# A change to a kernel

A Trainium2 kernel in Tile. Each change is traced through the code before it is run; then its result is given, and at the end why.

## The inputs

From the reference program:

~~~python
kernel_name = 'mk_macaron_d2_jaxref_r8_47e290'
~~~

The reference program's inputs, by name, type and shape:

~~~text
L0_attn_x: float32 [2, 1024, 128]
L0_attn_W_qkv: float32 [384, 128]
L0_attn_b_qkv: float32 [384]
L0_ffn_Win: float32 [128, 64]
L0_ffn_bin_: float32 [64]
L0_ffn_W1: float32 [64, 16]
L0_ffn_b1: float32 [64, 16]
L0_ffn_W2: float32 [64, 16]
L0_ffn_b2: float32 [64]
L0_ffn_Wout: float32 [64, 128]
L0_ffn_bout: float32 [128]
L1_attn_Wi_f: float32 [772, 128]
L1_attn_conv_w_f: float32 [512, 1, 4]
L1_attn_conv_b_f: float32 [512]
L1_attn_dt_bias_f: float32 [4]
L1_attn_A_log_f: float32 [4]
L1_attn_D_f: float32 [4]
L1_attn_norm_w_f: float32 [256]
L1_attn_Wo_f: float32 [128, 256]
L1_attn_Wi_b: float32 [772, 128]
L1_attn_conv_w_b: float32 [512, 1, 4]
L1_attn_conv_b_b: float32 [512]
L1_attn_dt_bias_b: float32 [4]
L1_attn_A_log_b: float32 [4]
L1_attn_D_b: float32 [4]
L1_attn_norm_w_b: float32 [256]
L1_attn_Wo_b: float32 [128, 256]
L1_ffn_gate_w: float32 [8, 128]
L1_ffn_w1: float32 [8, 128, 448]
L1_ffn_w2: float32 [8, 448, 128]
L1_ffn_w3: float32 [8, 128, 448]
~~~

## The kernel

This version passes the check below. Parts that the changes do not touch are left out, as marked.

~~~python
import math
from contextlib import ExitStack
from functools import partial
from itertools import chain
import numpy as np
import concourse.bass as bass
import concourse.tile as tile
from concourse import mybir
F32 = mybir.dt.float32
F32R = mybir.dt.float32r
I32 = mybir.dt.int32
AF = mybir.ActivationFunctionType
ALU = mybir.AluOpType
AX = mybir.AxisListType
PSUM = bass.MemoryType.PSUM
DRAM = bass.MemoryType.DRAM
B, T, D = 2, 1024, 128
NB = T // 128
E, CAP = 8, 320
NSLOT = E * CAP
FBS = (128, 128, 128, 64)
YB = 107
HOT = (6, 7)
WARM = 0
LOP = "PP"
KSE = "VAPP"
CHAIN = 3
NACT = 6
JORD = (4, 0, 5, 1, 6, 2, 7, 3)
EPS = 1e-5
SCALE = 1.0 / math.sqrt(8.0)
BOUND = 40.0
LG = "11"
RD = "11"
YF = "00"
YA = "00"
HP = "00"
AHEAD, CVP, LB, LC, SIDE0, SIDE = 1, 1, 1, 2, 4, 1
BUFS = dict(**{"as": 2}, raw=2, yg=3, rd=3, L=2, cth=1, xdt=2, xde=2, zs=2, ym=3, H=2, yT=2, xb=2, Gm=2, avs=1, o=2, mxq=1, sh=1, shh=1, shl=1)
SLOTS = (dict(xT="0", xn="1", cc="237"), dict(xT="4", xn="5", cc="689", r="68", sg="9", P="012374"))
E0 = dict(M="012345")
G1 = dict(A="6", B="7")
E1 = dict(M=("234567", "234567", "23567"))
L0 = dict(C="0", Q="1", T="1", R="2", Z="2", Y="3")
L1 = dict(C="4", Q="5", T="5", R="6", Z="6", Y="7")
H0 = dict(A="1")
H1 = dict(A="5")
P1 = dict(A="7")
F0 = dict(M="0123456")
F1 = dict(M=("01234567", "01234567", "01234567", "012345"), O="67")
def _bc(ap, shape):
    return ap.broadcast_to(shape)
class Net:
    def __init__(self, ctx, tc, I, out, stages=6):
        self.tc, self.nc, self.I, self.out, self.stages = tc, tc.nc, I, out, stages
        ec = ctx.enter_context
        pool = lambda st, name, **k: st.enter_context(tc.tile_pool(name=name, bufs=1, reuse_waits="tile", **k))
        self.cst = ec(tc.tile_pool(name="cst", bufs=1))
        self.sm = ec(tc.tile_pool(name="sm", bufs=2))
        self.dr = ec(tc.tile_pool(name="dr", bufs=1, space=DRAM))
        self.wp = pool(ctx, "wp")
        k4 = pool(ctx, "k4")
        A = ExitStack()
        self.big = pool(A, "att")
        with ExitStack() as S:
            self.ps, self.k4 = pool(S, "psA", space=PSUM), pool(S, "k4A")
            self.phase((dict(t="0123456789abc"),) * 2, False, A="012", B="34567")
            self.setup()
            self.run(self.ffn0(0, weights=self.ffnw))
            if stages > 1:
                self.attw()
                self.run(self.qkv(0))
            else:
                self.run(self.ffn0(1))
        self.k4 = k4
        if stages > 1:
            self.md = self.big2 = pool(A, "att2")
            with ExitStack() as S:
                self.ps = pool(S, "psB", space=PSUM)
                self.phase((dict(t="0123456"),) * 2, True, A="0", B="0")
                self.prep(0, 0)
                self.guard(0)
                self.attn(0, chain(self.clear(), self.ffn0(1), self.qkv(1)))
                self.prep(1, 0)
                self.guard(1)
                self.attn(1, self.early())
        A.close()
        P = ExitStack()
        self.ps = pool(P, "psC", space=PSUM)
        self.phase(SLOTS, False)
        self.big, self.mw, self.md = pool(ctx, "rest"), pool(ctx, "mw"), pool(ctx, "mdB")
        if stages > 3:
            self.moew()
        self.lnact = True
        pre = self.moe_pre if stages > 3 else None
        if stages > 2:
            self.go(1, G1, self.ffn0(1, pre))
        if stages > 3:
            self.go(0, E0, self.moe(0))
        if stages > 4:
            self.mambaw()
            self.go(1, E1, self.moe(1))
            self.banks[2:] = L0, L1
            self.go(0, H0, self.prelude(0))
            self.banks[1] = H1
            post = (lambda b, hot: [self.moe_pre(b, h, hot, True) for h in range(2)]) if stages > 5 else lambda b, hot: []
            self.mamba(0, [self.prelude(1)])
            self.banks[0] = H0
            self.mamba(1, post(0, ()))
            if stages > 5:
                self.go(1, P1, chain(*post(1, HOT)))
        elif stages > 3:
            self.go(0, {}, self.gather(0))
            self.go(1, E1, chain(self.moe(1), self.gather(1)))
        for b, f in enumerate((F0, F1)):
            if stages > 5:
                self.go(b, f, self.moe(b, HOT if b else ()))
                if b == 0:
                    self.go(b, f, self.gather(b))
            self.go(b, f, self.store(b))
        P.close()
    def go(self, b, banks, gen):
        self.banks[b] = banks
        for _ in gen:
            pass
    def store(self, b):
        for i in range(NB):
            self.nc.sync.dma_start(self.out[b, i * 128 : (i + 1) * 128, :], self.x[b][:, i, :])
            yield 0.2
    def early(self):
        if self.stages > 2:
            yield from self.ffn0(0, self.moe_pre if self.stages > 3 else None)
    def phase(self, slots, shadow, **banks):
        self.slots, self.shadow, self.banks, self.turn = slots, shadow, [banks, banks, {}, {}], {}
        self.wide = slots is SLOTS
        self.lnact = False
    @staticmethod
    def run(gen):
        for _ in gen:
            pass
    def pt(self, b, role, shape, name):
        q = self.banks[b].get(role) or self.banks[b]["M"]
        if not isinstance(q, str):
            q = q[min(self.step // 2, len(q) - 1)]
        k = self.turn[q] = self.turn.get(q, -1) + 1
        return self.ps.tile(shape, F32, name=name, tag="p" + q[k % len(q)], bufs=1)
    def t4(self, b, shape, name, role="t", dt=F32):
        q = self.slots[b].get(role) or self.slots[b]["t"]
        k = self.turn["s" + q] = self.turn.get("s" + q, -1) + 1
        c = q[k % len(q)]
        return (self.md if c in "789" and self.wide else self.k4).tile(shape, dt, name=name, tag="s" + c, bufs=1)
    def t1(self, b, shape, name, tag, dt=F32):
        return self.md.tile(shape, dt, name=name, tag=f"{tag}{b}", bufs=BUFS[tag])
    def ts(self, shape, name, b=0, dt=F32):
        n = math.prod(shape[1:])
        tag, bufs = ("ts1", 8) if n == 1 else ("ts16", 10) if n <= 16 else ("ts", 12)
        return self.sm.tile(shape, dt, name=name, tag=f"{tag}{b}", bufs=bufs)
    def ctile(self, name, shape, dt=F32):
        return self.cst.tile(shape, dt, name=name, tag=name)
    def cload(self, name, q=None, pool=None):
        ap = self.I[name]
        t = (pool or self.cst).tile(list(ap.shape), F32, name="c_" + name, tag="c_" + name)
        (q or self.nc.sync).dma_start(t, ap)
        return t
    def setup(self):
        nc, I = self.nc, self.I
        self.x, self.rt, self.lnout, self.lnh, self.ms, self.xc, self.cnt, self.sc, self.hot = [], {}, {}, {}, {}, {}, {}, {}, {}
        for b in range(B):
            self.x.append(self.ctile(f"x{b}", [128, NB, D]))
        self.loadx(0)
        self.fpk = self.wp.tile([128, 4, D], F32, name="fpk", tag="W2")
# ... lines 172 to 195 left out
        self.Xd = [self.dr.tile([NSLOT, D], F32, name=f"Xd{b}", tag=f"Xd{b}") for b in range(B)]
        self.vwd = self.dr.tile([len(HOT) * 2 * NB, 128], F32, name="vwd", tag="vwd")
        self.Yd = [self.dr.tile([NSLOT, D], F32, name=f"Yd{b}", tag=f"Yd{b}") for b in range(B)]
        self.gate = self.cload("gate", nc.scalar)
    def loadx(self, b):
        for h in range(2):
            rows = self.I["x"][b, h * 512 : (h + 1) * 512].rearrange("(i p) d -> p i d", p=128)
            self.nc.sync.dma_start(self.x[b][:, h * 4 : h * 4 + 4, :], rows)
    def warm(self):
        nc = self.nc
        z = self.t4(0, [128, 512], "z", dt=mybir.dt.bfloat16)
        nc.vector.memset(z, 0.0)
        for _ in range(WARM):
            nc.tensor.matmul(self.pt(0, "B", [128, 512], "pw"), z[:, 0:128], z, start=True, stop=True)
    def ffnw(self):
# ... lines 211 to 215 left out
        self.V = self.wp.tile([128, 8, D], F32, name="V", tag="W4")
# ... lines 217 to 231 left out
    def clear(self):
        nc = self.nc
        zz = self.t4(0, [128, 1024], "zz")
        nc.gpsimd.memset(zz, 0.0)
        for b in range(B):
            v = self.Xd[b].rearrange("(p r) d -> p (r d)", p=128)
            for s in range(0, 2560, 512):
                nc.sync.dma_start(v[:, s : s + 512], zz[:, 0:512])
            yield 1.0
    def mambaw(self):
        nc, I = self.nc, self.I
        self.wz = self.wp.tile([128, 512], F32, name="wz", tag="W2")
        nc.sync.dma_start(self.wz, I["wz"])
        nc.gpsimd.tensor_scalar(self.wz, self.wz, 0.5, 0.0, ALU.mult, ALU.add)
        self.wx = self.wp.tile([128, 2, 4, 128], F32, name="wx", tag="W4")
# ... lines 247 to 257 left out
        hb = self.mw.tile([128, 2, 8], F32, name="hb", tag="hb")
        nc.sync.dma_start(hb, I["headp"].partition_broadcast(128))
        self.dtb = hb[:, 0, :]
        self.Abc = self.mw.tile([128, 8], F32, name="Abc", tag="Abc")
# ... lines 262 to 264 left out
        self.Dg = self.mw.tile([128, 4, 128], F32, name="Dg", tag="Dg")
        for j in range(4):
            nc.gpsimd.tensor_scalar(self.Dg[:, j, :], self.ident, dc[:, j : j + 1], 0.0, ALU.mult, ALU.add)
        kr = self.mw.tile([128, 256], F32R, name="kr", tag="kr")
        kc = self.t1(1, [128, 256], "kc", "xdt")
        nc.sync.dma_start(kc, I["kmask"])
        nc.vector.tensor_copy(kr, kc)
        self.Kr = (kr[:, 0:128], kr[:, 128:256])
    def ln(self, b, h, half=False):
        nc = self.nc
        x = self.x[b]
        if self.lnh.get(b) is None:
            small = lambda name, w, n: self.sm.tile([128, NB] + w, F32, name=name, tag=f"{name}{b}", bufs=n)
            self.lnh[b] = small("st", [6], 2), small("mv", [2], 2), small("ve", [], 2), small("rs", [], 2), small("nm", [], 2)
            xT = None if half else self.t4(b, [128, T], "xT", "xT")
            self.lnout[b] = self.t4(b, [128, NB, D], "xn", "xn"), xT
            st, mv, ve, rs, nm = self.lnh[b]
        else:
            st, mv, ve, rs, nm = self.lnh[b]
            self.lnh[b] = None
        xn, xT = self.lnout[b]
        q = slice(h * 4, h * 4 + 4)
        for i in range(h * 4, h * 4 + 4):
            nc.vector.bn_stats(st[:, i, :], x[:, i, :])
            nc.vector.bn_aggr(mv[:, i, :], st[:, i, :])
        nc.vector.tensor_scalar(ve[:, q], mv[:, q, 1], EPS, None, ALU.add)
        nc.gpsimd.tensor_tensor(rs[:, q], ve[:, q], self.nhalf[:, q], ALU.pow)
        nc.vector.scalar_tensor_tensor(nm[:, q], mv[:, q, 0], -1.0, rs[:, q], ALU.mult, ALU.mult)
        for i in range(h * 4, h * 4 + 4):
            if not self.shadow and (i % 2 or self.lnact):
                nc.scalar.activation(xn[:, i, :], x[:, i, :], AF.Identity, bias=nm[:, i : i + 1], scale=rs[:, i : i + 1])
            else:
                nc.vector.tensor_scalar(xn[:, i, :], x[:, i, :], rs[:, i : i + 1], nm[:, i : i + 1], ALU.mult, ALU.add)
        yield 2.0
        pt = self.pt(b, "A", [128, 512], "pt")
        for i in range(4):
            nc.tensor.transpose(pt[:, i * 128 : (i + 1) * 128], xn[:, h * 4 + i, :], self.ident)
        if half:
            xT = self.lnout[b, h] = self.t1(b, [128, 512], "xTh", "L") if self.wide else self.t4(b, [128, 512], "xTh")
        else:
            xT = self.lnout[b, h] = xT[:, h * 512 : (h + 1) * 512]
        (nc.scalar.copy if h == 0 and not self.shadow else nc.vector.tensor_copy)(xT, pt)
        yield 1.0
    def proj(self, b, w, xT, n):
        ps = self.pt(b, "B", [128, 512], "proj")
        self.nc.tensor.matmul(ps, w, xT[:, n * 512 : (n + 1) * 512], start=True, stop=True)
        return ps
    def ffn0(self, b, then=None, weights=None):
        nc = self.nc
        for n in range(2):
            yield from self.ln(b, n)
        if weights:
            weights()
        fb = self.fbias[1 if self.shadow else 0]
        for n in range(2):
            xs = self.x[b][:, n * 4 : n * 4 + 4, :]
            nc.gpsimd.tensor_tensor(xs, xs, _bc(fb.unsqueeze(1), [128, 4, D]), ALU.add)
        xn, xT = self.lnout[b]
        x = self.x[b].rearrange("p i d -> p (i d)")
        for n in range(2):
            ps = self.proj(b, self.win2, xT, n)
            sg = self.t4(b, [128, 2, 512], "sg", "sg")
            s2 = sg[:, 0]
# ... lines 328 to 341 left out
            else:
# ... lines 343 to 345 left out
                def outs(r, w, last=False):
                    for i in range(4):
                        q = slice(i * 128, (i + 1) * 128)
                        nc.tensor.matmul(po[:, i, :], r[:, q], w, start=first[0], stop=last and i == 3)
                        first[0] = False
                for k, j in enumerate(JORD):
# ... lines 352 to 359 left out
                    if j < 8 - CHAIN:
                        outs(rj, self.V[:, j, :])
                    elif g is None:
                        g = sg[:, 1]
                        nc.vector.tensor_scalar(g, rj, self.w2c[:, j : j + 1], None, ALU.mult)
# ... lines 365 to 370 left out
            if then:
                yield from then(b, n)
    def attw(self):
        nc = self.nc
        self.wqkv = self.cload("wqkv", nc.scalar, self.big)
        self.bqk = self.cload("bqk", nc.scalar, self.big)
        self.bv = self.big.tile([128, D], F32, name="bv", tag="bv")
        nc.scalar.dma_start(self.bv, self.I["bv"].partition_broadcast(128))
        self.cs = self.cload("rope", nc.sync, self.big)
        qk = self.big.tile([128, 3, T], F32R, name="qk", tag="qk")
# ... lines 381 to 384 left out
        self.vaug = [self.big.tile([128, NB, 168], F32, name=f"va{b}", tag=f"va{b}") for b in range(B)]
# ... lines 386 to 388 left out
        self.shift = [self.dr.tile([32, T], F32, name=f"shift{b}", tag=f"shift{b}") for b in range(B)]
# ... lines 390 to 393 left out
    def flag(self):
# ... lines 395 to 409 left out
        fl = self.sm.tile([1, 1], I32, name="fl", tag="fl", bufs=1)
        nc.vector.tensor_scalar(fl, bm, (BOUND / (SCALE * (D + 1))) ** 2, None, ALU.is_gt)
        self.rv = nc.values_load(fl[0:1, 0:1], min_val=0, max_val=1)
    def qkv(self, b):
        nc = self.nc
        for n in range(2):
            yield from self.ln(b, n)
        xn, xT = self.lnout[b]
        hl = [[self.big.tile([128, T], F32R, name="hl", tag="hl", bufs=8) for _ in range(2)] for _ in range(2)]
        for n in range(2):
            sl = slice(n * 512, (n + 1) * 512)
            for t in (1, 0):
                hi, lo = hl[t]
                r = self.t4(b, [128, 2, 512], "r01")
                for c in range(2):
                    pp = self.proj(b, self.wqkv[:, 2 * t + c, :], xT, n)
                    nc.vector.scalar_tensor_tensor(
                        r[:, c], pp, self.bqk[:, 2 * t + c : 2 * t + c + 1], self.cs[:, c, sl], ALU.add, ALU.mult
# ... lines 428 to 438 left out
        for n in range(2):
            pv = self.pt(b, "B", [128, 4, D], "pv")
            for i in range(4):
                q = n * 4 + i
                nc.tensor.matmul(pv[:, i, :], xT[:, q * 128 : (q + 1) * 128], self.wqkv[:, 4, :], start=True, stop=True)
                nc.vector.tensor_add(
                    va[:, q, 0:144].rearrange("p (h c) -> p h c", c=9)[:, :, 0:8],
# ... lines 446 to 449 left out
    def guard(self, b):
        nc, tc = self.nc, self.tc
        with tc.If(self.rv > 0):
            if True:
                q, k = (self.t4(b, [128, T], "rot") for _ in range(2))
                for r, (hi, lo) in zip((q, k), self.split[b]):
                    nc.vector.tensor_add(r, hi, lo)
                mxq = self.t1(b, [128, 16, NB], "mxq", "mxq")
                qm = self.t4(b, [128, T], "qm")
                for h in range(16):
                    nc.vector.tensor_scalar(qm, q, self.headm[:, h : h + 1], None, ALU.mult)
                    for i in range(NB):
                        mh = self.ts([128, 2], "mh")
                        for n in range(2):
# ... lines 464 to 474 left out
                for h in range(16):
                    for t, s in enumerate((shh, shl)):
                        nc.sync.dma_start(
                            self.shift[b][2 * h + t, :].rearrange("(i q) -> i q", q=128),
                            s.bitcast(F32)[h * NB : (h + 1) * NB, :],
                        )
    def prep(self, b, hg):
# ... lines 482 to 489 left out
        kS = self.big2.tile([128, 4, T], F32R, name="kS", tag="kS", bufs=2)
# ... lines 491 to 498 left out
    def shifts(self, b, hg):
        self.nc.sync.dma_start(self.ready[0].bitcast(F32)[96:104, :], self.shift[b][hg * 8 : hg * 8 + 8, :])
        return self.ready
    def attn(self, b, side):
        nc, tc = self.nc, self.tc
        va = self.vaug[b]
        S = {0: self.shifts(b, 0)}
        U = [(hg, n, kb) for hg in range(4) for n in range(2) for kb in range(NB)]
        P, av = {}, {}
        def scores(u):
            hg, n, kb = U[u]
            qS, kS = S[hg]
            P[u] = self.big2.tile([128, 4, 512], F32, name="P", tag="P", bufs=2)
            for pr in range(2):
                sc = self.ps.tile([128, 2, 512], F32, name="sc", tag="p2", bufs=3)
# ... lines 514 to 522 left out
        def values(u):
            hg, n, kb = U[u]
            if kb == 0:
                av[hg, n] = self.ps.tile([128, 512], F32, name="av", tag="av", bufs=1)
            p = P.pop(u)
            for h in range(4):
                c0 = (hg * 4 + h) * 9
                nc.tensor.matmul(
# ... lines 531 to 533 left out
                    start=(kb == 0),
                    stop=(kb == NB - 1),
                    tile_position=(0, h * 32),
                )
# ... lines 538 to 541 left out
        def finish(u):
            hg, n, kb = U[u]
            avs = av.pop((hg, n))
            pT = self.ps.tile([128, 2, 512], F32, name="pT", tag="p2", bufs=3)
# ... lines 546 to 548 left out
            rin = self.sm.tile([128, 4, 4, 1], F32, name="rin", tag="rin", bufs=2)
# ... lines 550 to 555 left out
        with tc.manual_schedule(engines={mybir.EngineType.PE, mybir.EngineType.Activation}):
            for u in range(len(U) + 2):
                if u < len(U):
                    hg, n, kb = U[u]
                    if n == 0 and kb == 2 and hg < 3:
                        self.prep(b, hg + 1)
                        S[hg + 1] = self.shifts(b, hg + 1)
                    scores(u)
                if 0 <= u - 1 < len(U):
                    values(u - 1)
                if u >= 2 and U[u - 2][2] == NB - 1:
                    finish(u - 2)
        with tc.high_priority(offset=tc.cur_priority - p0):
            self.run(side)
    def moew(self):
        nc = self.nc
        self.w13h, self.w13l = [], []
        self.w2 = self.big.tile([128, E, 4, D], F32, name="w2", tag="w2")
# ... lines 574 to 576 left out
        for e in range(E):
            t = self.big.tile([128, 2, 896], F32R, name="w13", tag=f"w13{e}")
            h, l = t[:, 0], t[:, 1]
            for k, c0 in enumerate(range(0, 896, 256)):
                c1 = min(c0 + 256, 896)
                raw = self.t1(1, [128, c1 - c0], "raw", ("xdt", "xde", "zs")[(4 * e + k) % 3])
                nc.sync.dma_start(raw, self.I["w13"][:, e, c0:c1])
                hk, lk = h[:, c0:c1], l[:, c0:c1]
# ... lines 585 to 589 left out
                else:
# ... lines 591 to 593 left out
                    nc.vector.tensor_sub(lk, raw, hk.bitcast(F32))
            self.w13h.append(h), self.w13l.append(l)
    def route(self, b, h, hot):
        lim = float(hot[0] * CAP if hot else NSLOT)
        nc = self.nc
        xT = self.lnout[b, h]
        sh3 = [128, 4, E]
        pl = self.pt(b, "A", sh3, "pl")
        for i in range(4):
            nc.tensor.matmul(pl[:, i, :], xT[:, i * 128 : (i + 1) * 128], self.gate, start=True, stop=True)
        st = lambda name, shape=sh3, dt=F32: self.ts(shape, name, b, dt)
        mx = st("lmx", [128, 4, 1])
        nc.vector.tensor_reduce(mx, pl, AX.X, ALU.max)
# ... lines 607 to 616 left out
        desc = self.desc.rearrange("p (i e) -> p i e", e=E)
        ohs, ms = [], []
        cur = p
        for k in range(2):
# ... lines 621 to 628 left out
            nc.vector.tensor_tensor(oh, eq, _bc(mm, sh3), ALU.is_equal)
            ohs.append(oh), ms.append(m)
            if k == 0:
                cur = st("p2")
                nc.vector.scalar_tensor_tensor(cur, oh, -2.0, p, ALU.mult, ALU.add)
        small = lambda name, w, dt=F32, n=1: self.sm.tile([128] + w, dt, name=name, tag=f"{name}{b}", bufs=n)
        if h == 0:
            self.rt[b] = small("ix", [2, NB], I32), small("ixg", [2, NB], I32), small("wk", [2, NB])
            self.hot[b] = small("dk", [2, NB]), small("mk", [2, NB])
            self.cnt[b] = small("cnt", [E, 4])
        ix, ixg, wk = self.rt[b]
        M = st("M", [128, E, 4])
# ... lines 641 to 668 left out
        nc.vector.tensor_copy(ixg[:, :, q], dg)
        if hot:
            dk, mk = self.hot[b]
            nc.gpsimd.tensor_copy(dk[:, :, q], d)
            for k in range(2):
                nc.gpsimd.tensor_scalar(mk[:, k, q], ms[k].rearrange("p i o -> p (i o)"), 0.5, 0.0, ALU.mult, ALU.add)
            dw = st("dw", [128, 2, 4])
        else:
# ... lines 677 to 679 left out
        for k in range(2):
            nc.vector.tensor_mul(wk[:, k, q], d[:, k], ms[k].rearrange("p i o -> p (i o)"))
        yield 1.0
    def onehot(self, b, hot):
        nc = self.nc
        dk, mk = self.hot[b]
        vw = self.ts([128, len(hot), 2, NB], "vw", b)
        for n, e in enumerate(hot):
            a = self.ts([128, 2, NB], "hota", b)
            nc.vector.tensor_scalar(a, dk, float(e * CAP), None, ALU.is_ge)
            nc.vector.scalar_tensor_tensor(a, dk, float((e + 1) * CAP), a, ALU.is_lt, ALU.mult)
            for c, m in enumerate((dk, mk)):
                t = self.ts([128, 2, NB], "hott", b)
                nc.vector.tensor_mul(t, a, m)
                nc.vector.tensor_add(vw[:, n, c, :], t[:, 0], t[:, 1])
        w = len(hot) * 2 * NB
        pv = self.pt(b, "M", [w, 128], "pvw")
        nc.tensor.transpose(pv, vw.rearrange("p n c i -> p (n c i)"), self.ident)
        row = self.t1(b, [w, 128], "vwT", "yT")
        nc.vector.tensor_copy(row, pv)
        nc.sync.dma_start(self.vwd, row)
        rows = self.vwd.rearrange("(n c h i) t -> n c h (i t)", n=len(hot), c=2, h=2)
        P = self.P = {e: [self.t4(b, [YB, T], "P", "P") for _ in range(3)] for e in hot}
        loads = [(n, h) for n in range(len(hot)) for h in range(2)]
        vu = {}
        def load(n, h):
            vu[n, h] = [self.t1(0, [YB, 512], "vb", tag) for tag in ("rd", "L")]
            for c, t in enumerate(vu[n, h]):
                nc.sync.dma_start(t, rows[n, c, h].partition_broadcast(YB))
        load(*loads[0])
        yield
        for k, (n, h) in enumerate(loads):
            v, u = vu[n, h]
            if k + 1 < len(loads):
                load(*loads[k + 1])
            for j in range(3):
                o = P[hot[n]][j][:, h * 512 : (h + 1) * 512]
                ins = nc.vector.tensor_scalar(o, v, self.slot[:YB, n, j : j + 1], None, ALU.is_equal)
                self.tc.keep_in_program_order(ins)
                nc.gpsimd.tensor_mul(o, o, u)
                yield
    def moe_pre(self, b, h, hot=(), full=False):
        nc, tc = self.nc, self.tc
        yield from self.ln(b, h, not full)
        yield from self.route(b, h, hot)
        xn = self.lnout[b][0]
        ix = self.rt[b][0]
        if h == 0:
            self.sc[b] = []
        for i in range(h * 4, h * 4 + 4):
            for k in range(2):
                ins = nc.gpsimd.indirect_dma_start(
                    out=self.Xd[b],
                    out_offset=bass.IndirectOffsetOnAxis(ap=ix[:, k, i : i + 1], axis=0),
                    in_=xn[:, i, :],
                    in_offset=None,
                    bounds_check=NSLOT - 1,
                    oob_is_err=False,
                )
                for q in self.sc[b]:
                    tc.declare_no_dep(ins.ins, q.ins, reason="the rows of a scatter are disjoint")
                self.sc[b].append(ins)
            yield 2.2
    def moe(self, b, hot=()):
        nc = self.nc
        xs, gs = {}, {}
        def mm(ps, e, c0, n=128):
            w = slice(c0, c0 + n)
            wh, wl, (xh, xl) = self.w13h[e], self.w13l[e], xs[e]
            nc.tensor.matmul(ps, wh[:, w], xh, start=True, stop=False)
            nc.tensor.matmul(ps, wh[:, w], xl, start=False, stop=False)
            nc.tensor.matmul(ps, wl[:, w], xh, start=False, stop=True)
        def gated(th, u, p1, p3):
            nc.scalar.activation(th, p1, AF.Tanh)
            nc.vector.scalar_tensor_tensor(u, th, 1.0, p3, ALU.add, ALU.mult)
            nc.vector.tensor_mul(u, u, p1)
        def block(e, f):
            p1, p3 = self.pt(b, "M", [128, CAP], "ph1"), self.pt(b, "M", [128, CAP], "ph3")
            mm(p1, e, (0, 128, 512)[f])
            mm(p3, e, (256, 384, 640)[f])
            u = self.t1(b, [128, CAP], "u", ("xdt", "xde", "zs")[f])
            gated(self.t1(b, [128, CAP], "th", "ym"), u, p1, p3)
            gs.setdefault(e, []).append(u)
        def tail(e):
            p = self.pt(b, "M", [128, CAP], "pht")
            mm(p, e, 768)
            th = self.t1(b, [128, CAP], "th", "ym")
            if e % 2 == 0:
                gs["t"] = self.t1(b, [128, CAP], "u", "H")
            u = gs["t"]
            gs[e].append(u)
            r, q = slice(64 * (e % 2), 64 * (e % 2) + 64), slice(64 - 64 * (e % 2), 128 - 64 * (e % 2))
            gated(th[r], u[r], p[r], p[q])
        self.step = 0
        self.xload(b, 0, xs)
        side = self.onehot(b, hot) if hot else iter(())
        for e in range(E):
            self.step = e
            block(e, 0)
            if e != 1:
                next(side, None)
            yield 1.4
            if e > 0:
                self.yout(b, e - 1, gs, hot)
            if hot and e == hot[0]:
                yield from self.gather(b)
            if e < E - 1:
                self.xload(b, e + 1, xs)
            yield 2.0
            for f in (1, 2):
                block(e, f)
                if e > 0:
                    next(side, None)
                yield 1.4
            tail(e)
            yield 0.7
        self.yout(b, E - 1, gs, hot)
        if hot:
            for h in range(2):
                xs = self.x[b][:, h * 4 : h * 4 + 4, :]
                nc.vector.tensor_add(xs, xs, self.acc[h])
        yield 4.0
    def gather(self, b, blocks=range(NB)):
        nc = self.nc
        Yd = self.Yd[b]
        ix, ixg, wk = self.rt[b]
        for i in blocks:
            for k in range(2):
                yg = self.t1(b, [128, D], "yg", "yg")
                nc.gpsimd.indirect_dma_start(
                    out=yg,
                    out_offset=None,
                    in_=Yd,
                    in_offset=bass.IndirectOffsetOnAxis(ap=ixg[:, k, i : i + 1], axis=0),
                    bounds_check=NSLOT - 1,
                    oob_is_err=False,
                )
                xi = self.x[b][:, i, :]
                nc.vector.scalar_tensor_tensor(xi, yg, wk[:, k, i : i + 1], xi, ALU.mult, ALU.add)
            yield 2.2
    def xload(self, b, e, xs):
# ... lines 821 to 834 left out
        xs[e] = xh, xl
    def yout(self, b, e, gs, hot=()):
        nc = self.nc
        Yd = self.Yd[b]
        py = self.pt(b, "X", [YB, 3, D], "py")
# ... lines 840 to 854 left out
        nc.scalar.copy(y, py)
        if e in hot:
            if e == hot[0]:
                self.acc = [self.pt(b, "O", [128, 4, D], "acc") for _ in range(2)]
            for h in range(2):
                for i in range(4):
                    for j in range(3):
                        q = h * 512 + i * 128
                        nc.tensor.matmul(
                            self.acc[h][:, i, :],
                            self.P[e][j][:, q : q + 128],
                            y[:, j, :],
                            start=(e == hot[0] and i + j == 0),
                            stop=(e == hot[-1] and i == 3 and j == 2),
                        )
            return
# ... lines 871 to 873 left out
    def conv(self, d, qt, xT):
        nc = self.nc
        W = T // 4
        cc = self.t4(d, [128, 4, W], "cc", "cc")
        t0 = qt * W
        edge = qt == (0 if d == 0 else 3)
        w0, wn = (t0, W) if edge else (t0 - 3 if d == 0 else t0, W + 3)
        o0 = t0 - w0
        for j in range(4):
            ps = self.pt(2 + d, "C", [128, wn], "pcv")
            nc.tensor.matmul(ps, self.wx[:, d, j, :], xT[:, w0 : w0 + wn], start=True, stop=True)
            c = cc[:, j, :]
            cw = self.convw[:, d, j]
            nc.scalar.activation(c, ps[:, o0 : o0 + W], AF.Identity, bias=self.convb[:, d, j], scale=cw[:, 3:4])
            for k in range(3):
                s = 3 - k
                if not edge:
                    o, i_ = c, ps[:, 3 - s : 3 - s + W] if d == 0 else ps[:, s : s + W]
                elif d == 0:
                    o, i_ = c[:, s:], ps[:, : W - s]
                else:
                    o, i_ = c[:, : W - s], ps[:, s:W]
                nc.vector.scalar_tensor_tensor(o, i_, cw[:, k : k + 1], o, ALU.mult, ALU.add)
            if j % 2:
                th = self.t1(d, [128, 2, W], "cth", "rd")
                c = cc[:, j - 1 : j + 1, :]
                nc.scalar.activation(th, c, AF.Tanh)
                nc.vector.scalar_tensor_tensor(c, th, 1.0, c, ALU.add, ALU.mult)
        return cc
    def steps(self, b, n):
        nc, sm = self.nc, self.sm
        xT = self.lnout[b][1]
        sh = [128, NB, 8]
        mt = lambda name, shape, dt=F32: sm.tile(shape, dt, name=name, tag=f"{name}{b}", bufs=1)
        if self.ms.get(b) is None:
            self.ms[b] = mt("dt", sh), mt("dAs", [128, NB, 2, 8]), mt("ee", [128, 3, 2, NB, 4])
        dt, dAs, ee = self.ms[b]
        hh = [128, 4, 8]
        dA, dAr = self.ts(hh, "dA", b), self.ts(hh, "dAr", b, F32R)
        k = slice(n * 4, n * 4 + 4)
        pd = self.pt(b, "A", hh, "pd")
        for i in range(4):
            c = n * 4 + i
            nc.tensor.matmul(pd[:, i, :], xT[:, c * 128 : (c + 1) * 128], self.wdt, start=True, stop=True)
        v = self.ts(hh, "dv", b)
        nc.vector.tensor_tensor(v, pd, _bc(self.dtb.unsqueeze(1), hh), ALU.add)
        yield 1.0
        a = self.ts(hh, "da", b)
        nc.vector.scalar_tensor_tensor(a, v, -1.0, v, ALU.mult, ALU.max)
        e = self.ts(hh, "de", b)
        nc.scalar.activation(e, a, AF.Exp, scale=-1.0)
        z = self.ts(hh, "dz", b)
        nc.vector.tensor_scalar(z, e, 2.0, None, ALU.add)
        nc.vector.reciprocal(z, z)
        nc.vector.tensor_mul(z, z, e)
        w = self.ts(hh, "dw", b)
        nc.vector.tensor_mul(w, z, z)
        q = self.ts(hh, "dq", b)
        nc.vector.tensor_scalar(q, w, 2.0 / 15.0, None, ALU.mult)
        for m in (13, 11, 9, 7, 5, 3):
            nc.vector.scalar_tensor_tensor(q, q, 2.0 / m, w, ALU.add, ALU.mult)
        nc.vector.scalar_tensor_tensor(q, q, 2.0, z, ALU.add, ALU.mult)
        nc.vector.scalar_tensor_tensor(dt[:, k], v, 0.0, q, ALU.max, ALU.add)
        nc.vector.tensor_tensor(dA, dt[:, k], _bc(self.Abc.unsqueeze(1), hh), ALU.mult)
        nc.vector.tensor_copy(dAr, dA)
        nc.gpsimd.tensor_copy(dAs[:, k, 0, :], dAr.bitcast(F32))
        nc.vector.tensor_sub(dAs[:, k, 1, :], dA, dAr.bitcast(F32))
        yield 4.0
        pc = self.pt(b, "A", [128, 3, 2, 4, 4], "pc")
        for d in range(2):
            r = dA[:, :, 4 * d : 4 * d + 4]
            nc.tensor.matmul(pc[:, 0, d], self.Ule if d == 0 else self.Lge, r, start=True, stop=True)
            nc.tensor.matmul(pc[:, 1, d], self.Kr[d].bitcast(F32), r, start=True, stop=True)
            nc.tensor.matmul(pc[:, 2, d], self.ones, r, start=True, stop=True)
        for j in range(3):
            nc.scalar.activation(ee[:, j, :, k, :], pc[:, j], AF.Exp)
        for d in range(2):
            nc.vector.tensor_mul(ee[:, 1, d, k], ee[:, 1, d, k], dt[:, k, 4 * d : 4 * d + 4])
        yield 1.0
    def rates(self, d, a, msk):
        four = [128, 4, 128]
        if RD[d] == "1":
            rd = self.t1(d, four, "rd", "rd")
            s = self.t1(d, [128, 4], "as", "as")
            self.nc.gpsimd.tensor_add(s, a[:, 0], a[:, 1])
            self.nc.gpsimd.tensor_tensor(rd, _bc(msk.unsqueeze(1), four), _bc(s.unsqueeze(2), four), ALU.mult)
            return [(self.Kr[d].bitcast(F32), rd)]
        rds = []
        for q in range(2):
            rd = self.t1(d, four, "rd", "rd", F32R)
            self.nc.gpsimd.tensor_tensor(rd, _bc(msk.unsqueeze(1), four), _bc(a[:, q].unsqueeze(2), four), ALU.mult)
            rds.append((self.Kr[d], rd))
        return rds
    def prelude(self, b):
        self.ms[b] = None
        for h in (1, 0):
            yield from self.gather(b, range(h * 4 + 3, h * 4 - 1, -1))
            yield from self.ln(b, h)
            yield from self.steps(b, h)
    def mamba(self, b, sides):
        nc = self.nc
        sides = chain(*sides)
        xT = self.lnout[b][1]
        dt, dAs, ee = self.ms[b]
        xc = [{}, {}]
        s4 = [128, 4, 64]
        H = [None, None]
        A, Bs = {}, {}
        def on(flags, d):
            return flags[d] == "1"
        def ch(i, d):
            return i if d == 0 else NB - 1 - i
        def part_a(i, d):
            ci = ch(i, d)
            x0, x1, Bc, Cc = (xc[d][ci // 2][:, j, (ci % 2) * 128 : (ci % 2 + 1) * 128] for j in range(4))
            pt = self.pt(2 + d, "Q", [128, 512], "ptm")
            for j, s in enumerate((x0, x1, Bc)):
                nc.tensor.transpose(pt[:, j * 128 : (j + 1) * 128], s, self.ident)
            nc.tensor.matmul(pt[:, 384:512], Bc, Cc, start=True, stop=True)
            xb = self.t1(d, [128, 384], "xb", "xb")
            nc.scalar.copy(xb, pt[:, 0:384])
            msk = self.Ule if d == 0 else self.Lge
            Gm = self.t1(d, [128, 1, 128], "Gm", "Gm")
            nc.vector.tensor_mul(Gm[:, 0, :], pt[:, 384:512], msk)
            four = [128, 4, 128]
            rds = self.rates(d, dAs[:, ci, :, 4 * d : 4 * d + 4], msk)
            pD = self.pt(2 + d, "R", [128, 512], "pD")
            for q, (kr, rd) in enumerate(rds):
                nc.tensor.matmul(pD, kr, rd.rearrange("p h t -> p (h t)"), start=(q == 0), stop=(q == len(rds) - 1))
            L = self.t1(d, [128, 4, 128], "L", "L")
            nc.scalar.activation(L.rearrange("p h t -> p (h t)"), pD, AF.Exp)
            (nc.gpsimd if on(LG, d) else nc.vector).tensor_tensor(L, L, _bc(Gm, [128, 4, 128]), ALU.mult)
            xt = xb[:, 0:256].rearrange("p (h c) -> p h c", h=4)
            bch = lambda ap: _bc(ap.unsqueeze(2), s4)
            xdt = self.t1(d, s4, "xdt", "xdt")
            for h in range(4):
                nc.scalar.activation(xdt[:, h], xt[:, h], AF.Copy, scale=dt[:, ci, 4 * d + h : 4 * d + h + 1])
            xde = self.t1(d, s4, "xde", "xde")
            nc.gpsimd.tensor_tensor(xde, xt, bch(ee[:, 1, d, ci]), ALU.mult)
            A[i, d] = L, xb, xdt, xde, x0, x1, Cc
        def part_b(i, d):
            ci = ch(i, d)
            L, xb, xdt, xde, x0, x1, Cc = A.pop((i, d))
            fl = lambda t: t.rearrange("p h c -> p (h c)")
            bch = lambda ap: _bc(ap.unsqueeze(2), s4)
            pz = self.pt(2 + d, "Z", [128, 2, 256], "pzh")
            nc.tensor.matmul(pz[:, 0], xT[:, ci * 128 : (ci + 1) * 128], self.wz[:, d * 256 : (d + 1) * 256], start=True, stop=True)
            zs = self.t1(d, [128, 256], "zs", "zs")
            nc.scalar.activation(zs, pz[:, 0], AF.Tanh)
            nc.vector.scalar_tensor_tensor(zs, zs, 1.0, pz[:, 0], ALU.add, ALU.mult)
            py = self.pt(2 + d, "Y", [128, 2, 4, 64], "pym")
            for j, xj in enumerate((x0, x1)):
                nc.tensor.matmul(py[:, 0, 2 * j : 2 * j + 2, :], xj, self.Dg[:, 2 * d + j, :], start=(j == 0), stop=False)
            for h in range(4):
                nc.tensor.matmul(py[:, 0, h, :], L[:, h, :], xdt[:, h, :], start=False, stop=(h == 3))
            y = self.t1(d, s4, "ym", "ym")
            if i > 0:
                nc.tensor.matmul(fl(py[:, 1]), Cc, fl(H[d]), start=True, stop=True)
                if on(YA, d):
                    for h in range(4):
                        nc.scalar.activation(y[:, h], py[:, 1, h], AF.Copy, scale=ee[:, 0, d, ci, h : h + 1])
                else:
                    nc.vector.tensor_tensor(y, py[:, 1], bch(ee[:, 0, d, ci]), ALU.mult)
                nc.vector.tensor_add(y, y, py[:, 0])
            else:
                nc.scalar.copy(y, py[:, 0])
            if i < NB - 1:
                nc.tensor.matmul(pz[:, 1], xb[:, 256:384], fl(xde), start=True, stop=not (on(HP, d) and i > 0))
                Hn = self.t1(d, s4, "H", "H")
                if i == 0:
                    nc.vector.tensor_copy(fl(Hn), pz[:, 1])
                else:
                    nc.gpsimd.tensor_tensor(Hn, H[d], bch(ee[:, 2, d, ci]), ALU.mult)
                    if on(HP, d):
                        nc.tensor.matmul(pz[:, 1], self.ident, fl(Hn), start=False, stop=True)
                        nc.scalar.copy(fl(Hn), pz[:, 1])
                    else:
                        nc.vector.tensor_add(fl(Hn), fl(Hn), pz[:, 1])
                H[d] = Hn
            yf = fl(y)
            (nc.gpsimd if on(YF, d) else nc.vector).tensor_tensor(yf, yf, zs, ALU.mult)
            ss = self.ts([128, 1], "ss", d)
            nc.scalar.activation(fl(py[:, 0]), yf, AF.Square, accum_out=ss)
            rs = self.ts([128, 1], "rsm", d)
            nc.vector.tensor_scalar(ss, ss, 4.0 / 256.0, 4.0 * EPS, ALU.mult, ALU.add)
            nc.gpsimd.tensor_tensor(rs, ss, self.nhalf[:, 0:1], ALU.pow)
            Bs[i, d] = yf, rs
        def part_c(i, d):
            ci = ch(i, d)
            yf, rs = Bs.pop((i, d))
            pT = self.pt(2 + d, "T", [128, 3, 128], "pTm")
            for j in range(2):
                nc.tensor.transpose(pT[:, j, :], yf[:, j * 128 : (j + 1) * 128], self.ident)
            yT = self.t1(d, [128, 2, 128], "yT", "yT")
            nc.scalar.copy(yT, pT[:, 0:2, :])
            for j in range(2):
                nc.tensor.matmul(pT[:, 2, :], yT[:, j, :], self.wo[:, d, j, :], start=(j == 0), stop=(j == 1))
            xi = self.x[b][:, ci, :]
            nc.vector.scalar_tensor_tensor(xi, pT[:, 2, :], rs, xi, ALU.mult, ALU.add)
        S = [(i, d) for i in range(NB) for d in (1, 0)]
        def cv(i, d):
            if i < NB:
                q = ch(i, d) // 2
                xc[d][q] = self.conv(d, q, xT)
        for i in range(0, 2 * AHEAD, 2):
            for d in (1, 0):
                cv(i, d)
        for k in range(len(S) + LC):
            if 0 <= k - LC:
                part_c(*S[k - LC])
            if 0 <= k - LB < len(S):
                part_b(*S[k - LB])
            if k < len(S):
                i, d = S[k]
                part_a(i, d)
                if i % 2 == CVP:
                    cv(i - i % 2 + 2 * AHEAD, d)
            if k >= SIDE0 and k % SIDE == 0:
                next(sides, None)
        self.run(sides)
def _consts():
    f = np.float32
    i = np.arange(128)
    k, m = i[:, None], i[None, :]
    ident = (k == m).astype(f)
    ule = (k <= m).astype(f)
    lge = (k >= m).astype(f)
    kgt = (k > m).astype(f)
    klt = (k < m).astype(f)
    um1 = ule - 1
    ones = np.ones((128, 128), f)
    headm = (k // 8 == np.arange(16)[None, :]).astype(f)
    scanm = np.broadcast_to((np.arange(32) % 4 != 0).astype(f), (128, 32))
    desc = np.broadcast_to((8 - np.arange(32) % 8).astype(f), (128, 32))
    soff = np.broadcast_to(((np.arange(32) // 4) * CAP - 1).astype(f), (128, 32))
    row = np.where(i < 96, (i % 32) // 8, np.where(i < 104, (i - 96) // 2, 9))
    hsel = (row[:, None] == np.arange(4)[None, :]).astype(f)
    s0 = np.array([0, YB, CAP - YB])
    slot = np.array(HOT)[None, :, None] * CAP + s0[None, None, :] + i[:, None, None]
    slot[: 3 * YB - CAP, :, 2] = -1
    slot = slot.reshape(128, 6).astype(f)
    return np.concatenate([kgt, klt], 1), np.concatenate([ident, ule, lge, um1, ones, headm, scanm, desc, soff, hsel, slot], 1)
def _rope():
    f = np.float32
    freqs = (f(1.0) / np.power(f(10000.0), np.arange(0, 8, 2, dtype=f) / f(8))).astype(f)
    ang = (np.arange(T, dtype=f)[:, None] * freqs[None, :]).astype(f)
    cos, sin = np.cos(ang).astype(f), np.sin(ang).astype(f)
    ch = np.arange(128)
    i = (ch % 8) // 2
    c = cos[:, i].T
    s = sin[:, i].T * np.where(ch % 2 == 0, f(-1), f(1))[:, None]
    return np.stack([c, s], 1).astype(f)
def _arrays(inp):
    g = {k: np.asarray(v) for k, v in inp.items()}
    A = {}
# ... lines 1129 to 1132 left out
    A["win2"] = np.concatenate([Win, Win], 1)
    two = lambda a: np.concatenate([a[:, :8], a[:, 8:]], 0)
    b = g["L0_ffn_bin_"][:, None]
    b2 = g["L0_ffn_b2"][:, None]
# ... lines 1137 to 1167 left out
    A["wdt"] = np.concatenate([w[768:].T for w in Wi], 1)
    cv = []
    for s in "fb":
        w = g[f"L1_attn_conv_w_{s}"].reshape(4, 128, 4)
        c = g[f"L1_attn_conv_b_{s}"].reshape(4, 128, 1)
        cv.append(np.concatenate([w, c], 2).transpose(1, 0, 2))
    A["mconv"] = np.stack(cv, 1)
    A["normw"] = np.stack([g[f"L1_attn_norm_w_{s}"].reshape(2, 128).T for s in "fb"], 1)
    A["wo"] = np.stack([g[f"L1_attn_Wo_{s}"].T.reshape(2, 128, 128).transpose(1, 0, 2) for s in "fb"], 1)
# ... lines 1177 to 1179 left out
def build(nc, arrays, stages=6):
    I = {
        k: nc.dram_tensor(f"in_{k}_dram", v.shape, mybir.dt.from_np(v.dtype), kind="ExternalInput").ap()
        for k, v in arrays.items()
    }
    out = nc.dram_tensor("out_0_dram", (B, T, D), F32, kind="ExternalOutput").ap()
    with tile.TileContext(nc, schedule_with_timeline_sim=True) as tc, ExitStack() as ctx:
        Net(ctx, tc, I, out, stages)
def kernel(**inputs):
    import concourse.bacc as bacc
    from concourse.bass_utils import run_bass_kernel_spmd
    A = _arrays(inputs)
    nc = bacc.Bacc("TRN2", target_bir_lowering=False, num_devices=1)
    build(nc, A)
    r = run_bass_kernel_spmd(nc, [{f"in_{k}_dram": v for k, v in A.items()}], core_ids=[0])
    return r.results[0]["out_0_dram"]
~~~

## The check

Each version is built for the chip and then run in the instruction-level simulator with its race detector on. The run must end, and the outputs must be finite and agree with the reference within bounds. A version can fail by a data race, a semaphore race, a deadlock, NaN or inf, wrong values, a read of memory that it has not written, or a refusal by the build. The simulator fills memory that was never written with NaN and refuses most reads of bytes that still belong to an earlier tile. Tile gives a tile its slot at its first write; tiles of one tag take their slots in the order in which the code first writes them, while other ready work may be reordered; a deadlock over slots is found when the kernel is built.

## Change 1, to the kernel above

~~~diff
--- before.py
+++ after.py
@@ -35,7 +35,9 @@
 YF = "00"
 YA = "00"
 HP = "00"
-AHEAD, CVP, LB, LC, SIDE0, SIDE = 1, 1, 1, 2, 4, 1
+AHEAD, CVP, LB, LC = 1, 1, 2, 4
+TICKS = 1
+PRE1=26
 BUFS = dict(**{"as": 2}, raw=2, yg=3, rd=3, L=2, cth=1, xdt=2, xde=2, zs=2, ym=3, H=2, yT=2, xb=2, Gm=2, avs=1, o=2, mxq=1, sh=1, shh=1, shl=1)
 SLOTS = (dict(xT="0", xn="1", cc="237"), dict(xT="4", xn="5", cc="689", r="68", sg="9", P="012374"))
 E0 = dict(M="012345")
@@ -103,12 +105,9 @@
             self.banks[2:] = L0, L1
             self.go(0, H0, self.prelude(0))
             self.banks[1] = H1
-            post = (lambda b, hot: [self.moe_pre(b, h, hot, True) for h in range(2)]) if stages > 5 else lambda b, hot: []
-            self.mamba(0, [self.prelude(1)])
-            self.banks[0] = H0
-            self.mamba(1, post(0, ()))
+            self.scan(stages > 5)
             if stages > 5:
-                self.go(1, P1, chain(*post(1, HOT)))
+                self.go(1, P1, self.post(1, HOT))
         elif stages > 3:
             self.go(0, {}, self.gather(0))
             self.go(1, E1, chain(self.moe(1), self.gather(1)))
@@ -970,12 +969,12 @@
             yield from self.gather(b, range(h * 4 + 3, h * 4 - 1, -1))
             yield from self.ln(b, h)
             yield from self.steps(b, h)
-    def mamba(self, b, sides):
-        nc = self.nc
-        sides = chain(*sides)
-        xT = self.lnout[b][1]
-        dt, dAs, ee = self.ms[b]
-        xc = [{}, {}]
+    def post(self, b, hot=()):
+        for h in range(2):
+            yield from self.moe_pre(b, h, hot, True)
+    def scan(self, post):
+        nc = self.nc
+        xc = {}
         s4 = [128, 4, 64]
         H = [None, None]
         A, Bs = {}, {}
@@ -983,9 +982,10 @@
             return flags[d] == "1"
         def ch(i, d):
             return i if d == 0 else NB - 1 - i
-        def part_a(i, d):
+        def part_a(b, i, d):
+            dt, dAs, ee = self.ms[b]
             ci = ch(i, d)
-            x0, x1, Bc, Cc = (xc[d][ci // 2][:, j, (ci % 2) * 128 : (ci % 2 + 1) * 128] for j in range(4))
+            x0, x1, Bc, Cc = (xc[b, d, ci // 2][:, j, (ci % 2) * 128 : (ci % 2 + 1) * 128] for j in range(4))
             pt = self.pt(2 + d, "Q", [128, 512], "ptm")
             for j, s in enumerate((x0, x1, Bc)):
                 nc.tensor.transpose(pt[:, j * 128 : (j + 1) * 128], s, self.ident)
@@ -1010,10 +1010,11 @@
                 nc.scalar.activation(xdt[:, h], xt[:, h], AF.Copy, scale=dt[:, ci, 4 * d + h : 4 * d + h + 1])
             xde = self.t1(d, s4, "xde", "xde")
             nc.gpsimd.tensor_tensor(xde, xt, bch(ee[:, 1, d, ci]), ALU.mult)
-            A[i, d] = L, xb, xdt, xde, x0, x1, Cc
-        def part_b(i, d):
+            A[b, i, d] = L, xb, xdt, xde, x0, x1, Cc
+        def part_b(b, i, d):
+            ee, xT = self.ms[b][2], self.lnout[b][1]
             ci = ch(i, d)
-            L, xb, xdt, xde, x0, x1, Cc = A.pop((i, d))
+            L, xb, xdt, xde, x0, x1, Cc = A.pop((b, i, d))
             fl = lambda t: t.rearrange("p h c -> p (h c)")
             bch = lambda ap: _bc(ap.unsqueeze(2), s4)
             pz = self.pt(2 + d, "Z", [128, 2, 256], "pzh")
@@ -1057,10 +1058,10 @@
             rs = self.ts([128, 1], "rsm", d)
             nc.vector.tensor_scalar(ss, ss, 4.0 / 256.0, 4.0 * EPS, ALU.mult, ALU.add)
             nc.gpsimd.tensor_tensor(rs, ss, self.nhalf[:, 0:1], ALU.pow)
-            Bs[i, d] = yf, rs
-        def part_c(i, d):
+            Bs[b, i, d] = yf, rs
+        def part_c(b, i, d):
             ci = ch(i, d)
-            yf, rs = Bs.pop((i, d))
+            yf, rs = Bs.pop((b, i, d))
             pT = self.pt(2 + d, "T", [128, 3, 128], "pTm")
             for j in range(2):
                 nc.tensor.transpose(pT[:, j, :], yf[:, j * 128 : (j + 1) * 128], self.ident)
@@ -1070,27 +1071,40 @@
                 nc.tensor.matmul(pT[:, 2, :], yT[:, j, :], self.wo[:, d, j, :], start=(j == 0), stop=(j == 1))
             xi = self.x[b][:, ci, :]
             nc.vector.scalar_tensor_tensor(xi, pT[:, 2, :], rs, xi, ALU.mult, ALU.add)
-        S = [(i, d) for i in range(NB) for d in (1, 0)]
-        def cv(i, d):
-            if i < NB:
+        S = [(b, i, d) for b in range(B) for i in range(NB) for d in (1, 0)]
+        def cv(k):
+            if k < len(S):
+                b, i, d = S[k]
                 q = ch(i, d) // 2
-                xc[d][q] = self.conv(d, q, xT)
-        for i in range(0, 2 * AHEAD, 2):
-            for d in (1, 0):
-                cv(i, d)
+                xc[b, d, q] = self.conv(d, q, self.lnout[b][1])
+        sides = [self.prelude(1)]
+        def tick():
+            for _ in range(TICKS):
+                if sides and next(sides[0], None) is None:
+                    sides.pop(0)
+        for k in range(0, 4 * AHEAD, 4):
+            cv(k)
+            cv(k + 1)
         for k in range(len(S) + LC):
+            if k == PRE1:
+                for g in sides:
+                    self.run(g)
+                sides = []
             if 0 <= k - LC:
                 part_c(*S[k - LC])
+                if k - LC == len(S) // 2 - 1 and post:
+                    sides.append(self.post(0))
+                    self.banks[0] = H0
             if 0 <= k - LB < len(S):
                 part_b(*S[k - LB])
             if k < len(S):
-                i, d = S[k]
-                part_a(i, d)
+                part_a(*S[k])
+                i = S[k][1]
                 if i % 2 == CVP:
-                    cv(i - i % 2 + 2 * AHEAD, d)
-            if k >= SIDE0 and k % SIDE == 0:
-                next(sides, None)
-        self.run(sides)
+                    cv(k - 2 * (i % 2) + 4 * AHEAD)
+            tick()
+        for g in sides:
+            self.run(g)
 def _consts():
     f = np.float32
     i = np.arange(128)
~~~

### Trace

1. The diff, hunk by hunk:
- Constants: `LB, LC` go from 1, 2 to 2, 4. `SIDE0, SIDE` go away. `TICKS = 1` and `PRE1=26` come in.
- `Net.__init__`: the two `self.mamba` calls become one `self.scan(stages > 5)`. The `banks[0] = H0` assignment moves inside it, and `post` becomes a method.
- `scan` head: `xc` is keyed by (b, d, q). `H` is shared by both batches.
- `part_a`, `part_b`, `part_c` take `b`. They fetch `dt, dAs, ee` from `self.ms[b]` and `xT` from `self.lnout[b][1]` when called.
- Driver: `S` holds 32 entries over both batches. `cv(k)` runs convolutions ahead, `tick()` advances one side generator per step, and `k == PRE1` drains what remains of it. `post(0)` is appended after `part_c` of entry 15.

2. Buffers under the longer lags. At trip k the order is `part_c(k-4)`, `part_b(k-2)`, `part_a(k)`. The entries k, k-2 and k-4 have the same `d`. For tags `L`, `xb`, `xdt`, `xde` (2 slots per d), the tiles of k-2 are consumed by `part_b` before `part_a(k)` writes new ones, so one set is pending. `ym` (3 slots) is written in `part_b(k-2)` after `part_c(k-4)` has emitted its read. `ss` and `rsm` live in an 8-slot tag. No slot deadlock comes from these.

3. Convolution tiles. `cc` rotates over three tags per d: "237" and "689". At k=3 (i=1, d=0), `cv(3 - 2 + 4)` = `cv(5)` writes a new `cc` while entry 3 still awaits its `part_b`. Two tiles are live against three slots. At the next convolution (k=7) the older one has had its last `part_b` at k=5. This closes.

4. State across the batch boundary. Does batch 1 inherit `H[d]` from batch 0? With i = 0, `if i > 0` skips the `Cc` matmul on `H[d]`, and `if i == 0:` copies `pz[:, 1]` into a new `Hn`. Batch 0's last entry does not need a successor either, by `if i < NB - 1`. The shared list is harmless.

5. Batch 0's replaced tiles. `post(0)` is appended at k-4 = 15, so k = 19. The last reader of batch 0's `xT`, `part_b` of entry 15, was emitted at k = 17. `self.lnout[0]` is replaced only afterwards, and `full=True` keeps the full `xT` form. Bank "1" is then shared by `H0` and `L0` through the same tag, so Tile orders its users. This closes.

6. How far does `prelude(1)` get? Its yields are counted from the code:
- h = 1: `gather` of four blocks, nexts 1 to 4; `ln`, nexts 5 and 6; `steps`, nexts 7, 8, 9.
- h = 0: `gather`, nexts 10 to 13; `ln`, nexts 14 and 15; `steps`, nexts 16, 17, 18.
The 19th next finds it exhausted. The yields are numbers, so `next(sides[0], None) is None` holds only on exhaustion. `tick()` stands at the end of each trip, so before the work of trip k exactly k nexts have run. The drain at `k == PRE1` comes only at 26.

7. First batch 1 reads, the convolutions. At k=14 (i=7, d=1), `cv(16)` takes ch = 7, q = 3, an edge for d=1, and reads `xT[:, 768:1024]`. That half was copied at next 6. At k=15, `cv(17)` takes q = 0, an edge for d=0, and reads `xT[:, 0:256]`. That half is written in next 15, run by the tick of k=14. It is just in time.

8. Batch 1 `part_a`, first call: k=16 is (1, 0, d=1), ci = 7. It reads `dt`, `dAs` and `ee[:, 1, 1, 7]`. All come from `steps(1, 1)`, whose last part ran at next 9. This closes.

9. Second call: k=17 is (1, 0, d=0), ci = 0. Seventeen nexts have run.
- Next 16 emitted `pd` and `v`.
- Next 17 ran up to `yield 4.0`, writing `dt[:, 0:4]` and `dAs[:, 0:4]`. The rates and `xdt` scales are therefore ready.
- Next 18 would run `nc.scalar.activation(ee[:, j, :, k, :], pc[:, j], AF.Exp)` with k = `slice(0, 4)`. It is run by the tick at the end of trip 17, after `part_a`.
But `part_a` emits `nc.gpsimd.tensor_tensor(xde, xt, bch(ee[:, 1, d, ci]), ALU.mult)`, reading `ee[:, 1, 0, 0]`.

10. Could those bytes have an earlier writer? `prelude(1)` sets `self.ms[1] = None`, and `steps(1, 1)` makes the tile `ee` under tag `ee1`, bufs 1, in `self.sm`. No other printed line names that tag. Only chunks 4 to 7 were written, at next 9. Chunk 0 of the tile has no writer before the read. Tile derives dependences from the accesses in code order, so the later activation becomes a write after this read and cannot supply it. No schedule repairs this. The tile already has its slot from the chunk 4 to 7 writes, so no missing slot stops the build.

11. What follows: `xde` is computed from bytes that nothing has written, and, were the run to go on past that read, `part_b(1, 0, 0)` at k=19 would put it into `pz[:, 1]` and so into `H[0]` for the whole forward scan of batch 1. At k=18 (ci = 6) the reads are covered, and `part_b` of entry 17 at k=19 reads `xde` only. The drain at 26 finds nothing to do, since the generator ended at the tick of k=18. The late value of `PRE1` leaves trip 17 one next short.

12. Remaining places: `self.go(1, P1, self.post(1, HOT))` runs after the scan has emitted every `part_c` of batch 1, and `post(0)` is finished by the closing loop. The left-out lines of `route` bear on neither count.

13. Weighing: slots, banks and the batch boundary hold. The certain fault is the read of `ee[:, 1, 0, 0]` of batch 1 at trip 17, one tick before its write. The forecast is a read of never-written memory, with NaN in the outputs as the less likely name for the same fault.

Verdict before the run: it reads memory that it has not written, or goes out of bounds (chance of passing: 4 in 100).

### Result

The version read memory that it had not written, or went out of bounds.

~~~text
RuntimeError: Attempt to read data for sbuf tensor ee_7693 (id: 1061) accessed memory that's uninitialized
~~~

## Trying a fix

Steps 9 to 11 found it: `ee_7693` is batch 1's `ee`, whose chunk 0 `part_a` reads in trip 17 before the eighteenth next writes it. The repair must finish `prelude(1)` before batch 1 starts at trip 16; `PRE1` already exists for that drain.

~~~diff
--- before.py
+++ after.py
@@ -38,5 +38,5 @@
 AHEAD, CVP, LB, LC = 1, 1, 2, 4
 TICKS = 1
-PRE1=26
+PRE1=16
 BUFS = dict(**{"as": 2}, raw=2, yg=3, rd=3, L=2, cth=1, xdt=2, xde=2, zs=2, ym=3, H=2, yT=2, xb=2, Gm=2, avs=1, o=2, mxq=1, sh=1, shh=1, shl=1)
 SLOTS = (dict(xT="0", xn="1", cc="237"), dict(xT="4", xn="5", cc="689", r="68", sg="9", P="012374"))
~~~

At trip 16 sixteen nexts have run; the drain emits the last two, so every chunk of `ee` is written before batch 1's first `part_a`. Each `steps` takes eight `ts1` tiles of twelve slots, so no slot shortage arises. The new risk is `post(0)`: no drain at 26 catches it now, so it interleaves from trip 19 until the closing loop. Its tags and bank 1 are the ones it used in the old driver, and batch 0's readers are past. Chance of passing: 88 in 100.

The patched version passed the check.

The run confirms that draining `prelude(1)` at trip 16 cures the fault in the simulator; the patched version was not run on a chip. "The repair must finish `prelude(1)` before batch 1 starts at trip 16" is too strict: by the code, the eighteenth next is needed only before trip 17's `part_a`. The patch gives up the interleaving of the last two nexts. "Until the closing loop" is not borne out by the printed lines: `post(0)` has fourteen printed yields and the ticks of trips 19 to 35 give seventeen nexts, so it would end at trip 33; only further yields in left-out lines of `route` could carry it on to the closing loop.

## Why change 1 failed

The rule comes from the code and the message: a dependence follows emission order, so a later write cannot feed an earlier read. In the original kernel `self.run(sides)` closed `mamba(0, ...)` before `mamba(1, ...)` began.

A chip would be harmed: by the emitted code, `xde` takes leftover bytes and carries them through `pz[:, 1]` into `H[0]`.

The trace in hindsight. The forecast was right, and steps 6 and 9 decided it; their counts (18 nexts needed, 17 run before trip 17) hold.

Step 11 is false in "The drain at 26 finds nothing to do": `prelude(1)` has ended, but `post(0)`, appended at k = 19, has had 7 nexts of at least 14, so the drain runs the rest. Step 12's "`post(0)` is finished by the closing loop" fails for the same reason.

Step 11's "reads `xde` only" is also false: `part_b` of entry 17 reads `L`, `xb`, `xdt`, `x0` and `x1` too, though nothing of `ee`.

The result bears out the missing writer of step 10, and the patched version passes once that write is emitted first.

To carry over. When a generator that produces data is interleaved with the loop that consumes it, count the nexts run before each consumer's first read, chunk by chunk, and place the forced drain ahead of the earliest read that those nexts do not cover.
